# A change to a kernel

A Trainium2 kernel in Tile for eight cores. Each change is traced through the code before it is run; then its result is given, and at the end why.

## The inputs

From the reference program:

~~~python
kernel_name = 'mk_adj_resnorm_d1_adj_r2_5a28fe'
_drawn_inputs = setup_float32
def setup_float32(seed: int=0):
    np.random.seed(seed)
    _w = jnp.asarray
    def _rec_inputs():
        import jax
        import jax.numpy as jnp
        _gk = jax.random.key(0)
        x = 7.22e-05 + 1 * jax.random.normal(jax.random.fold_in(_gk, 1), (128, 128, 512), jnp.float32)
        _a = jax.random.bernoulli(jax.random.fold_in(_gk, 2), 0.125, (128, 128, 128))
        _a = jnp.logical_or(_a, jnp.swapaxes(_a, -1, -2))
        _a = jnp.logical_or(_a, jnp.eye(128, dtype=bool))
        _af = _a.astype(jnp.float32)
        _af = _af * jax.random.uniform(jax.random.fold_in(_gk, 3), (128, 128, 128), jnp.float32, 0.05, 4.42607)
        adj = _af
        return (x, adj)
    x, adj = _rec_inputs()
    def _L0_gnn_setup():
        import jax, jax.numpy as jnp
        import numpy as np
        NUM_HEADS = 16
        key = jax.random.key(0)
        ks = jax.random.split(key, 7)
        B, N, D = (16, 256, 512)
        return {'x': jax.random.normal(ks[0], (B, N, D), dtype=jnp.float32), 'spatial_encoding': jax.random.normal(ks[1], (B, N, N), dtype=jnp.float32), 'edge_encoding': jax.random.normal(ks[2], (B, N, N), dtype=jnp.float32), 'Wq': jax.random.normal(ks[3], (D, D), dtype=jnp.float32) * D ** (-0.5), 'Wk': jax.random.normal(ks[4], (D, D), dtype=jnp.float32) * D ** (-0.5), 'Wv': jax.random.normal(ks[5], (D, D), dtype=jnp.float32) * D ** (-0.5), 'Wo': jax.random.normal(ks[6], (D, D), dtype=jnp.float32) * D ** (-0.5)}
    _L0_gnn_all = _L0_gnn_setup()
    _L0_gnn_in = {k: v for k, v in _L0_gnn_all.items() if k in ('Wq', 'Wk', 'Wv', 'Wo')}
    del _L0_gnn_all
    return {'x': x, 'adj': adj, 'L0_gnn_Wq': _L0_gnn_in['Wq'], 'L0_gnn_Wk': _L0_gnn_in['Wk'], 'L0_gnn_Wv': _L0_gnn_in['Wv'], 'L0_gnn_Wo': _L0_gnn_in['Wo']}
def setup_float32(seed=0):
    import zlib
    import numpy as np
    out = dict(_drawn_inputs(seed))
    spreads = {}
    factors = {}
    for name, (base, spread) in spreads.items():
        noise = np.random.default_rng([zlib.crc32(name.encode()), seed]).standard_normal(out[name].shape)
        drawn = base * np.exp(spread * noise) if base else spread * noise
        out[name] = jnp.asarray(drawn.astype(out[name].dtype))
    for name, factor in factors.items():
        out[name] = (out[name] * factor).astype(out[name].dtype)
    return out
def setup_inputs():
    return {k: jnp.asarray(v).astype(jnp.bfloat16) for k, v in setup_float32(0).items()}
~~~

## The kernel

This version passes the check below.

~~~python
from concourse import mybir, bass
from concourse.masks import make_identity
from concourse.libnrt import PhysicalAddress, get_dma_mask_from_physical, logical_to_physical_core_id
ACT = mybir.ActivationFunctionType
ALU = mybir.AluOpType
BF = mybir.dt.bfloat16
F32 = mybir.dt.float32
POOL, SP = mybir.EngineType.Pool, mybir.EngineType.SP
NB, N, D, H, HD = 16, 128, 512, 16, 32
XG = (1, 1, 2, 4, 8)
BIG = 1e30
NSPLIT = 4
SENT = [[0, 1, 2, 3], [4, 5], [6, 7]] + [[b] for b in range(8, 16)]
NL = 8
def input_shard_spec():
    return {
        "x": (("core_a", "core_b", "hbm"), None, None),
        "adj": (("core_a", "core_b", "hbm"), None, None),
    }
def kernel(tc, ins, outs):
    nc = tc.nc
    out = outs[0]
    recv = nc.dram_tensor("recv_y", [8, NB, N, D], BF)
    with (
        tc.sbuf_pool(name="const", bufs=1) as const,
        tc.sbuf_pool(name="work", bufs=2) as work,
        tc.sbuf_pool(name="small", bufs=3) as small,
        tc.psum_pool(name="ps", bufs=1) as ps,
    ):
        nc.scalar.preload_act_table_set("natural_log_exp_and_others")
        wt = {k: const.tile([128, 4, D], BF, name=f"wt_{k}") for k in ("q", "k", "v", "o")}
        xT = [const.tile([128, 4, n * N], BF, name=f"xT{i}") for i, n in enumerate(XG)]
        x_sb = const.tile([128, NB, D], BF, name="x_sb")
        adj = const.tile([128, NB, N], BF, name="adj")
        xt_of = []
        for i, n in enumerate(XG):
            xt_of += [(xT[i], k) for k in range(n)]
        def load_xt(i):
            b0 = sum(XG[:i])
            nc.sync.dma_start_transpose(xT[i][:], ins["x"][b0:b0 + XG[i]].rearrange("b n d -> (b n) d"))
        def load_wt(k):
            nc.sync.dma_start_transpose(wt[k][:], ins[f"L0_gnn_W{k}"][:, :])
        def load_adj(lo, hi):
            nc.sync.dma_start(out=adj[:, lo:hi, :], in_=ins["adj"][lo:hi].rearrange("b n m -> n b m"))
        def load_x(lo, hi):
            nc.sync.dma_start(out=x_sb[:, lo:hi, :], in_=ins["x"][lo:hi].rearrange("b n d -> n b d"))
        load_x(0, 1)
        load_wt("q")
        load_wt("k")
        load_xt(1)
        load_adj(0, 2)
        load_wt("v")
        load_xt(2)
        load_adj(2, 4)
        load_wt("o")
        load_xt(3)
        load_x(1, 2)
        load_xt(4)
        load_adj(4, NB)
        load_x(2, NB)
        idf = const.tile([128, 128], F32, name="idf")
        make_identity(nc, idf[:])
        idb = const.tile([128, 128], BF, name="idb")
        nc.vector.tensor_copy(idb[:], idf[:])
        turn = [0]
        def psw(shape, dt, name, tag=None):
            if tag is None:
                turn[0] += 1
                tag = f"w{turn[0] % 3}"
            return ps.tile(shape, dt, name=name, tag=tag)
        v_tiles = [const.tile([128, H, HD + 1], BF, name=f"v{k}") for k in range(2)]
        for v in v_tiles:
            nc.gpsimd.memset(v[:, :, HD:HD + 1], 1.0)
        proj = {}
        def project_qk(b, name):
            xt, i = xt_of[b]
            p = psw([128, 4, N], F32, "pp")
            for c in range(4):
                for dk in range(4):
                    nc.tensor.matmul(p[:, c, :], lhsT=wt[name][:, dk, c * 128:(c + 1) * 128], rhs=xt[:, dk, i * N:(i + 1) * N], start=dk == 0, stop=dk == 3)
            t = proj[name, b] = work.tile([128, 4, N], BF, name=f"{name}T")
            if name == "q":
                nc.scalar.mul(t[:], p[:], 0.5 * D ** -0.5)
            else:
                nc.scalar.copy(t[:], p[:])
        def project_v(b, evict=True):
            xt, i = xt_of[b]
            p = psw([128, D], F32, "pp")
            for dk in range(4):
                nc.tensor.matmul(p[:], lhsT=xt[:, dk, i * N:(i + 1) * N], rhs=wt["v"][:, dk, :], start=dk == 0, stop=dk == 3)
            proj["v", b] = p
            if evict:
                evict_v(b)
        def evict_v(b):
            p = proj["v", b]
            nc.scalar.copy(v_tiles[b % 2][:, :, 0:HD], p[:].rearrange("p (h d) -> p h d", h=H))
        mhalf = const.tile([128, 1], F32, name="mhalf")
        nc.gpsimd.memset(mhalf[:], -0.5)
        eps = const.tile([128, 1], F32, name="eps")
        nc.gpsimd.memset(eps[:], 1e-5)
        ys = {}
        def head(s):
            return 4 * (s % 4) + s // 4
        class Batch:
            def __init__(self, b):
                self.b = b
            def scores(self):
                qT, kT = proj["q", self.b], proj["k", self.b]
                self.S = [ps.tile([128, 4, N], F32, name=f"S{j}", tag=f"S{j}") for j in range(4)]
                for c in range(4):
                    for j in range(4):
                        r = slice(32 * j, 32 * j + 32)
                        nc.tensor.matmul(self.S[j][:, c, :], lhsT=qT[r, c, :], rhs=kT[r, c, :], start=True, stop=True, tile_position=(32 * j, 0))
                self.nm = small.tile([128, H], F32, name="nm")
                self.P = work.tile([128, H, N], BF, name="P")
                self.na = [None, None]
            def bias_max(self, lo, hi):
                for s in range(lo, hi):
                    if s % 8 == 0:
                        self.na[s // 8] = work.tile([128, 8, N], F32, name=f"na{s // 8}")
                    nc.vector.tensor_tensor_reduce(out=self.na[s // 8][:, s % 8, :], in0=self.S[s // 4][:, s % 4, :], in1=adj[:, self.b, :], scale=-2.0, scalar=3e38, op0=ALU.add, op1=ALU.min, accum_out=self.nm[:, s:s + 1])
            def shift(self, lo, hi, eng=None):
                na = self.na[lo // 8][:, lo % 8:lo % 8 + hi - lo, :]
                (eng or nc.gpsimd).tensor_tensor(na, na, self.nm[:, lo:hi].unsqueeze(2).to_broadcast([128, hi - lo, N]), op=ALU.subtract)
            def expo(self, lo, hi):
                nc.scalar.activation(self.P[:, lo:hi, :], self.na[lo // 8][:, lo % 8:lo % 8 + hi - lo, :], ACT.Exp, scale=-1.0)
            def zero_rows(self):
                self.zb = small.tile([128, H], F32, name="zb")
                nc.gpsimd.tensor_scalar(self.zb[:], self.nm[:], 0.0, BIG, op0=ALU.is_equal, op1=ALU.mult)
            def p_transpose(self, half, tag=None):
                if half == 0:
                    self.PT = work.tile([128, H, N], BF, name="PT")
                    self.o_sb = work.tile([128, H, HD], BF, name="o_sb")
                    self.po = [None, None]
                    self.pt = [None, None]
                p = self.pt[half] = psw([128, 8, N], BF, "ptp", tag)
                for s in range(8):
                    nc.tensor.transpose(p[:, s, :], self.P[:, 8 * half + s, :], idb[:])
            def p_evict(self, half, copy, lo=0, hi=8):
                copy(self.PT[:, 8 * half + lo:8 * half + hi, :], self.pt[half][:, lo:hi, :])
            def pv(self, half, tag=None):
                v = v_tiles[self.b % 2]
                po = self.po[half] = psw([128, 8, HD + 1], F32, "po", tag)
                for s in range(8):
                    nc.tensor.matmul(po[:, s, :], lhsT=self.PT[:, 8 * half + s, :], rhs=v[:, head(8 * half + s), :], start=True, stop=True)
            def norm_steps(self, half):
                t = small.tile([128, 8], F32, name="t")
                den = small.tile([128, 8], F32, name="den")
                def test():
                    nc.vector.scalar_tensor_tensor(t[:], self.po[half][:, :, HD], -127.998, self.zb[:, 8 * half:8 * half + 8], op0=ALU.add, op1=ALU.mult)
                def recip():
                    nc.vector.reciprocal(den[:], self.po[half][:, :, HD])
                def guard():
                    nc.vector.scalar_tensor_tensor(den[:], t[:], 0.0, den[:], op0=ALU.is_le, op1=ALU.mult)
                def scale():
                    ov = self.o_sb[:].rearrange("p (c j) d -> p j c d", j=4)
                    nc.vector.tensor_tensor(
                        ov[:, 2 * half:2 * half + 2], self.po[half][:, :, 0:HD].rearrange("p (j c) d -> p j c d", j=2),
                        den[:].rearrange("p (j c) -> p j c", j=2).unsqueeze(3).to_broadcast([128, 2, 4, HD]), op=ALU.mult)
                return [test, recip, guard, scale]
            def o_transpose(self, tag=None):
                pt = self.ot = psw([128, 4, N], BF, "otp", tag)
                of = self.o_sb[:].rearrange("p h d -> p (h d)")
                for c in range(4):
                    nc.tensor.transpose(pt[:, c, :], of[:, c * 128:(c + 1) * 128], idb[:])
            def o_transpose_halves(self, tags, copies):
                of = self.o_sb[:].rearrange("p h d -> p (h d)")
                self.oT = work.tile([128, 4, N], BF, name="oT")
                pts = [psw([128, 2, N], BF, "otp", tag) for tag in tags]
                for c in range(4):
                    nc.tensor.transpose(pts[c // 2][:, c % 2, :], of[:, c * 128:(c + 1) * 128], idb[:])
                for k in range(2):
                    copies[k](self.oT[:, 2 * k:2 * k + 2, :], pts[k][:])
            def o_evict(self, copies=(nc.scalar.copy,)):
                self.oT = work.tile([128, 4, N], BF, name="oT")
                w = 4 // len(copies)
                for k, copy in enumerate(copies):
                    copy(self.oT[:, w * k:w * k + w, :], self.ot[:, w * k:w * k + w, :])
            def residual(self, tag="py"):
                self.on_pe = True
                self.py = ps.tile([128, D], F32, name="py", tag=tag)
                nc.tensor.matmul(self.py[:], lhsT=idb[:], rhs=x_sb[:, self.b, :], start=True, stop=False)
            def project_o(self, on_pe, lo=0, hi=4):
                if on_pe is False:
                    self.on_pe = False
                    self.py = ps.tile([128, D], F32, name="py", tag="py")
                py = self.py
                for c in range(lo, hi):
                    nc.tensor.matmul(py[:], lhsT=self.oT[:, c, :], rhs=wt["o"][:, c, :], start=c == 0 and not self.on_pe, stop=c == 3)
                self.z = py
            def z_evict(self):
                if not self.on_pe:
                    z = self.z = work.tile([128, D], F32, name="z", bufs=3)
                    nc.scalar.copy(z[:], self.py[:])
            def z_add(self):
                if not self.on_pe:
                    nc.gpsimd.tensor_tensor(self.z[:], self.z[:], x_sb[:, self.b, :], op=ALU.add)
            def stats(self):
                self.st = small.tile([128, 6], F32, name="st")
                nc.vector.bn_stats(self.st[:], self.z[:])
            def aggr(self):
                self.mv = small.tile([128, 2], F32, name="mv")
                nc.vector.bn_aggr(self.mv[:], self.st[:])
            def var_eps(self):
                self.ve = small.tile([128, 1], F32, name="ve")
                nc.vector.tensor_scalar_add(self.ve[:], self.mv[:, 1:2], 1e-5)
            def rstd(self):
                rs = self.rs = small.tile([128, 2], F32, name="rs")
                nc.gpsimd.tensor_tensor(rs[:, 0:1], self.ve[:], mhalf[:], op=ALU.pow)
                nc.gpsimd.tensor_scalar(rs[:, 1:2], self.mv[:, 0:1], -1.0, rs[:, 0:1], op0=ALU.mult, op1=ALU.mult)
            def neg_mean(self):
                self.nmu = small.tile([128, 1], F32, name="nmu")
                nc.vector.tensor_scalar(self.nmu[:], self.mv[:, 0:1], -1.0, None, op0=ALU.mult)
            def log_var(self):
                self.lv = small.tile([128, 1], F32, name="lv")
                nc.scalar.activation(self.lv[:], self.mv[:, 1:2], ACT.Ln, bias=eps[:])
            def rstd_late(self):
                rs = self.rs = small.tile([128, 2], F32, name="rs")
                nc.scalar.activation(rs[:, 0:1], self.lv[:], ACT.Exp, scale=-0.5)
            def bias_late(self):
                nc.scalar.activation(self.rs[:, 1:2], self.nmu[:], ACT.Copy, scale=self.rs[:, 0:1])
            def residual_half(self, k, tag):
                if k == 0:
                    self.pyh = [None, None]
                p = self.pyh[k] = ps.tile([128, D // 2], F32, name="pyh", tag=tag)
                nc.tensor.matmul(p[:], lhsT=idb[:], rhs=x_sb[:, self.b, k * 256:k * 256 + 256], start=True, stop=False)
            def project_half(self, k):
                for c in range(4):
                    nc.tensor.matmul(self.pyh[k][:], lhsT=self.oT[:, c, :], rhs=wt["o"][:, c, k * 256:k * 256 + 256], start=False, stop=c == 3)
            def stats_half(self, k):
                if k == 0:
                    self.st = small.tile([128, 2, 6], F32, name="sth")
                nc.vector.bn_stats(self.st[:, k, :], self.pyh[k][:])
            def apply_halves(self):
                y = const.tile([128, D], BF, name=f"y{self.b}")
                nc.vector.tensor_scalar(y[:, 0:256], self.pyh[0][:], self.mv[:, 0:1], self.rs[:, 0:1], op0=ALU.subtract, op1=ALU.mult)
                nc.scalar.activation(y[:, 256:512], self.pyh[1][:], ACT.Identity, bias=self.rs[:, 1:2], scale=self.rs[:, 0:1])
                ys[self.b] = y
            def center_apply_halves(self):
                y = const.tile([128, D], BF, name=f"y{self.b}")
                zc = work.tile([128, D // 2], F32, name="zc")
                nc.vector.tensor_scalar(zc[:], self.pyh[1][:], self.mv[:, 0:1], None, op0=ALU.subtract)
                nc.vector.tensor_scalar(y[:, 0:256], self.pyh[0][:], self.mv[:, 0:1], self.rs[:, 0:1], op0=ALU.subtract, op1=ALU.mult)
                nc.scalar.activation(y[:, 256:512], zc[:], ACT.Copy, scale=self.rs[:, 0:1])
                ys[self.b] = y
            def apply(self):
                y = self.y = const.tile([128, D], BF, name=f"y{self.b}")
                nc.scalar.activation(y[:], self.z[:], ACT.Identity, bias=self.rs[:, 1:2], scale=self.rs[:, 0:1])
                ys[self.b] = y
        land = const.tile([128, NL, 7, D], BF, name="land")
        sem_of = {b: k for k, bs in enumerate(SENT) for b in bs}
        def parts(b):
            return [(1, 6, sem_of[b]), (6, 8, len(SENT) + b - (NB - NSPLIT))] if b >= NB - NSPLIT else [(1, 8, sem_of[b])]
        def landing(b, lo, hi):
            return recv[lo:hi, b] if b < NB - NL else land[:, b - (NB - NL), lo - 1:hi - 1, :]
        def send(cc, bs):
            for arm in tc.SwitchCoreId([POOL, SP], n=256):
                rank = arm.logical % 8
                root = logical_to_physical_core_id(arm.logical - rank, arm.node_id_4)
                if rank == 0:
                    if bs[0] == 0:
                        cc.wait_entry_barrier(synchronizes=[recv[:], land[:]])
                    for b in bs:
                        group = SENT[sem_of[b]]
                        nc.sync.dma_start(out=out[b], in_=ys[b][:])
                        rows = out[:].rearrange("(r b) n d -> b r n d", b=NB)[b]
                        for lo, hi, sem in parts(b):
                            engines = [get_dma_mask_from_physical(logical_to_physical_core_id(arm.logical + r, arm.node_id_4), root) for r in range(lo, hi)]
                            here = landing(b, lo, hi)
                            if b == group[0]:
                                cc.wait_inc(cc.sems[sem], len(group) * sum(bin(m).count("1") for m in engines), acquire=[landing(k, lo, hi) for k in group])
                            if b < NB - NL:
                                nc.sync.dma_start(
                                    out=rows[lo:hi].rearrange("r n d -> r (n d)").rearrange("r (q e) -> q r e", q=16),
                                    in_=here.rearrange("r n d -> r (n d)").rearrange("r (q e) -> q r e", q=16),
                                )
                            else:
                                nc.sync.dma_start(out=rows[lo:hi].rearrange("r n d -> n r d"), in_=here)
                else:
                    pa = PhysicalAddress.from_phys(root, node_id=arm.node_id_4)
                    mask = get_dma_mask_from_physical(int(arm) % 128, root)
                    for b in bs:
                        (sem,) = [sem for lo, hi, sem in parts(b) if lo <= rank < hi]
                        there = recv[rank, b] if b < NB - NL else land[:, b - (NB - NL), rank - 1, :]
                        cc.remote_dma(there, ys[b][:], remote_sem=cc.sems[sem], pid=pa.pnc, routing_id=pa.rid, dma_engine_mask=mask)
        def period(p, cc):
            cur = Batch(p)
            B[p] = cur
            p1 = B.get(p - 1)
            p2 = B.get(p - 2)
            p3 = B.get(p - 3)
            p4 = B.get(p - 4)
            cur.scores()
            if p2:
                p2.o_transpose()
            cur.bias_max(0, 4)
            if p1:
                p1.p_transpose(0)
                p1.expo(8, 16)
                p1.p_evict(0, nc.vector.tensor_copy)
            if p2:
                p2.o_evict()
            cur.bias_max(4, 8)
            cur.shift(0, 8)
            project_qk(p + 1, "q")
            if p1:
                p1.p_transpose(1)
                p1.p_evict(1, nc.scalar.copy)
            project_qk(p + 1, "k")
            if p4:
                p4.apply()
            if p1:
                p1.pv(0)
                p1.pv(1)
            cur.bias_max(8, NB)
            catch_up = p == NB - 2
            if p3:
                p3.stats()
            if catch_up:
                send(cc, [p - 4])
                p3.aggr()
                p3.var_eps()
                p3.rstd()
            cur.shift(8, 16)
            cur.zero_rows()
            cur.expo(0, 8)
            if p4 and not catch_up and SENT[sem_of[p - 4]][-1] == p - 4:
                send(cc, SENT[sem_of[p - 4]])
            if catch_up:
                p2.residual()
                p3.apply()
                send(cc, [p - 3])
            if p2:
                p2.project_o(catch_up)
                p2.z_evict()
                p2.z_add()
            n0, n1 = (p1.norm_steps(0), p1.norm_steps(1)) if p1 else ([], [])
            for k in range(4):
                if p1:
                    n0[k]()
                    n1[k]()
                if p3 and not catch_up:
                    if k == 0:
                        p3.aggr()
                    if k == 1:
                        p3.var_eps()
            if p3 and not catch_up:
                p3.rstd()
            project_v(p)
            if catch_up:
                p2.stats()
        def first_periods():
            dve, act = nc.vector.tensor_copy, nc.scalar.copy
            b0, b1, b2, b3 = [Batch(b) for b in range(4)]
            for b in (b0, b1, b2, b3):
                B[b.b] = b
            project_qk(0, "q")
            project_qk(0, "k")
            project_qk(1, "q")
            b0.scores()
            b0.bias_max(0, 8)
            b0.shift(0, 8)
            project_qk(1, "k")
            project_v(0)
            b0.bias_max(8, 16)
            b0.shift(8, 16)
            b0.zero_rows()
            project_qk(2, "q")
            b1.scores()
            b0.expo(0, 8)
            b1.bias_max(0, 8)
            b1.shift(0, 8)
            project_qk(2, "k")
            b0.expo(8, 16)
            project_v(1)
            b0.p_transpose(0)
            b0.p_transpose(1)
            b0.p_evict(1, act)
            b1.bias_max(8, 16)
            b1.shift(8, 16)
            b1.zero_rows()
            b0.p_evict(0, dve)
            b2.scores()
            b1.expo(0, 8)
            project_qk(3, "q")
            b0.pv(0, "py")
            b0.pv(1)
            b1.expo(8, 16)
            project_qk(3, "k")
            n0, n1 = b0.norm_steps(0), b0.norm_steps(1)
            b2.bias_max(0, 6)
            for k in range(4):
                n0[k]()
                n1[k]()
                if k < 2:
                    b2.bias_max(k + 6, k + 7)
            b2.shift(0, 8)
            b1.p_transpose(0)
            b1.p_evict(0, dve)
            b1.p_transpose(1, "py")
            b0.o_transpose()
            b1.p_evict(1, act)
            b0.o_evict()
            project_v(2)
            b2.bias_max(8, 16)
            b2.shift(8, 16)
            b2.zero_rows()
            b1.pv(0)
            b1.pv(1)
            b2.expo(0, 8)
            b0.project_o(False, 0, 2)
            b3.scores()
            n0, n1 = b1.norm_steps(0), b1.norm_steps(1)
            for k in range(4):
                n0[k]()
                n1[k]()
                b3.bias_max(k, k + 1)
            b0.project_o(None, 2, 4)
            b0.z_evict()
            b3.bias_max(4, 8)
            b3.shift(0, 8)
            b0.z_add()
            project_qk(4, "q")
            b2.p_transpose(0)
            b2.p_evict(0, dve)
            b2.expo(8, 16)
            b1.o_transpose()
            b1.o_evict()
            project_qk(4, "k")
            b2.p_transpose(1)
            b2.p_evict(1, act)
            b1.project_o(False)
            b1.z_evict()
            b2.pv(0)
            b2.pv(1)
            b3.bias_max(8, 16)
            b3.shift(8, 16)
            b3.zero_rows()
            b3.expo(0, 8)
            b1.z_add()
            n0, n1 = b2.norm_steps(0), b2.norm_steps(1)
            for k in range(4):
                n0[k]()
                n1[k]()
            b0.stats()
            b0.aggr()
            b0.var_eps()
            b0.rstd()
            project_v(3)
        def keep_warm(n, tag):
            p = psw([128, 8, N], BF, "warm", tag)
            for c in range(n):
                nc.tensor.transpose(p[:, c % 8, :], idb[:], idb[:])
        def last_period(cc):
            dve, act = nc.vector.tensor_copy, nc.scalar.copy
            b15 = B[NB - 1] = Batch(NB - 1)
            b14, b13, b12 = (B[NB - k] for k in range(2, 5))
            b15.scores()
            b14.p_transpose(0)
            t_a = f"w{turn[0] % 3}"
            b15.bias_max(0, 2)
            b12.aggr()
            b14.p_evict(0, act)
            b12.log_var()
            b12.rstd_late()
            b14.expo(8, 16)
            b15.bias_max(2, 3)
            b12.neg_mean()
            b13.o_transpose()
            t_b = f"w{turn[0] % 3}"
            b15.bias_max(3, 4)
            b15.shift(0, 4)
            b13.o_evict((dve,))
            b12.bias_late()
            b12.apply()
            b15.bias_max(4, 8)
            b15.shift(4, 8)
            project_v(NB - 1, evict=False)
            t_c = f"w{turn[0] % 3}"
            b13.residual(t_b)
            b13.project_o(True)
            b14.p_transpose(1, "S0")
            evict_v(NB - 1)
            b15.bias_max(8, 12)
            b15.shift(8, 12)
            b15.bias_max(12, 16)
            b15.shift(12, 16)
            b15.zero_rows()
            send(cc, [NB - 4])
            b14.p_evict(1, dve)
            b14.pv(0, t_a)
            keep_warm(4, "py")
            b14.pv(1, "S1")
            b15.expo(0, 8)
            b13.stats()
            n0, n1 = b14.norm_steps(0), b14.norm_steps(1)
            n0[0]()
            b13.aggr()
            n1[0]()
            n0[1]()
            n1[1]()
            n0[2]()
            b13.neg_mean()
            n1[2]()
            n0[3]()
            n1[3]()
            keep_warm(6, "py")
            b14.residual_half(0, "py")
            b14.residual_half(1, t_c)
            b15.p_transpose(0, "S2")
            b13.log_var()
            b15.expo(8, 16)
            b13.rstd_late()
            b13.bias_late()
            b15.p_evict(0, dve)
            b14.o_transpose(t_a)
            b15.p_transpose(1, "S3")
            b14.o_evict((dve,))
            b13.apply()
            b15.p_evict(1, act)
            b15.pv(0, "S0")
            b14.project_half(0)
            b14.project_half(1)
            b15.pv(1, "S1")
            b15.residual_half(0, "S3")
            b15.residual_half(1, t_b)
            n0, n1 = b15.norm_steps(0), b15.norm_steps(1)
            for k in range(4):
                n0[k]()
            b14.stats_half(0)
            b14.stats_half(1)
            n1[0]()
            b14.aggr()
            n1[1]()
            b14.neg_mean()
            n1[2]()
            n1[3]()
            b14.log_var()
            b14.rstd_late()
            b14.bias_late()
            b14.apply_halves()
            keep_warm(8, "S2")
            b15.o_transpose_halves(("S0", t_a), (dve, act))
            keep_warm(2, "S2")
            for k in range(2):
                b15.project_half(k)
                b15.stats_half(k)
            b15.aggr()
            b15.log_var()
            b15.rstd_late()
            b15.center_apply_halves()
            send(cc, [NB - 3, NB - 2, NB - 1])
        B = {}
        engines = {mybir.EngineType.PE, mybir.EngineType.DVE, mybir.EngineType.Activation, POOL}
        with tc.manual_schedule(engines=engines):
            for k in range(3):
                p = psw([128, 8, N], BF, "warm")
                for c in range(8):
                    nc.tensor.transpose(p[:, c, :], idb[:], idb[:])
            p = psw([128, 4, N], BF, "xtp")
            for c in range(4):
                nc.tensor.transpose(p[:, c, :], x_sb[:, 0, c * 128:(c + 1) * 128], idb[:])
            nc.vector.tensor_copy(xT[0][:], p[:])
            first_periods()
            with tc.collective(replica_groups=[list(range(8))], shared_outs=[recv[:], land[:]], sems=len(SENT) + NSPLIT) as cc:
                for p in range(4, NB - 1):
                    period(p, cc)
                last_period(cc)
~~~

## The check

Each version is built for the chip and then run in the instruction-level simulator with its race detector on. The run must end, and the outputs must be finite and agree with the reference within bounds. A version can fail by a data race, a semaphore race, a deadlock, NaN or inf, wrong values, a read of memory that it has not written, or a refusal by the build. The simulator fills memory that was never written with NaN and refuses most reads of bytes that still belong to an earlier tile. Tile gives a tile its slot at its first write; tiles of one tag take their slots in the order in which the code first writes them, while other ready work may be reordered; a deadlock over slots is found when the kernel is built.

## Change 1, to the kernel above

~~~diff
--- before.py
+++ after.py
@@ -9,7 +9,7 @@
 NB, N, D, H, HD = 16, 128, 512, 16, 32
 XG = (1, 1, 2, 4, 8)
 BIG = 1e30
-NSPLIT = 4
+NSPLIT = 6
 SENT = [[0, 1, 2, 3], [4, 5], [6, 7]] + [[b] for b in range(8, 16)]
 NL = 8
 def input_shard_spec():
@@ -62,6 +62,8 @@
         make_identity(nc, idf[:])
         idb = const.tile([128, 128], BF, name="idb")
         nc.vector.tensor_copy(idb[:], idf[:])
+        ind = const.tile([8, 8, N], BF, name="ind")
+        nc.gpsimd.tensor_scalar(ind[:], idf[0:8, 0:8].unsqueeze(2).to_broadcast([8, 8, N]), -1.0, None, op0=ALU.mult)
         turn = [0]
         def psw(shape, dt, name, tag=None):
             if tag is None:
@@ -83,9 +85,9 @@
                 nc.scalar.mul(t[:], p[:], 0.5 * D ** -0.5)
             else:
                 nc.scalar.copy(t[:], p[:])
-        def project_v(b, evict=True):
+        def project_v(b, evict=True, tag=None):
             xt, i = xt_of[b]
-            p = psw([128, D], F32, "pp")
+            p = psw([128, D], F32, "pp", tag)
             for dk in range(4):
                 nc.tensor.matmul(p[:], lhsT=xt[:, dk, i * N:(i + 1) * N], rhs=wt["v"][:, dk, :], start=dk == 0, stop=dk == 3)
             proj["v", b] = p
@@ -114,6 +116,35 @@
                 self.nm = small.tile([128, H], F32, name="nm")
                 self.P = work.tile([128, H, N], BF, name="P")
                 self.na = [None, None]
+            def scores_wide(self):
+                qT, kT = proj["q", self.b], proj["k", self.b]
+                self.S = [ps.tile([128, 4, N], F32, name=f"S{j}", tag=f"S{j}") for j in range(4)]
+                for c in range(4):
+                    for j in range(4):
+                        r = slice(32 * j, 32 * j + 32)
+                        nc.tensor.matmul(self.S[j][:, c, :], lhsT=qT[r, c, :], rhs=kT[r, c, :], start=c == 0, stop=False, tile_position=(32 * j, 0))
+                self.nm = small.tile([128, H], BF, name="nmb")
+                self.P = work.tile([128, H, N], BF, name="P")
+            def add_adj(self, j, start=False):
+                nc.tensor.matmul(self.S[j][:], lhsT=idb[:], rhs=adj[:, self.b, :].unsqueeze(1).to_broadcast([128, 4, N]), start=start, stop=not start)
+            def row_max(self, j):
+                nc.vector.tensor_reduce(out=self.nm[:, 4 * j:4 * j + 4], in_=self.S[j][:], op=ALU.max, axis=mybir.AxisListType.X)
+            def sub_max(self, half, tag):
+                qT, kT = proj["q", self.b], proj["k", self.b]
+                p = psw([8, N], BF, "nmt", tag)
+                nc.tensor.transpose(p[:], self.nm[:, 8 * half:8 * half + 8], idb[:])
+                for k in range(2):
+                    self.add_adj(2 * half + k, True)
+                for c in range(4):
+                    for j in (2 * half, 2 * half + 1):
+                        r = slice(32 * j, 32 * j + 32)
+                        nc.tensor.matmul(self.S[j][:, c, :], lhsT=qT[r, c, :], rhs=kT[r, c, :], start=False, stop=False, tile_position=(32 * j, 0))
+                t = small.tile([8, N], BF, name="nmT")
+                nc.vector.tensor_copy(t[:], p[:])
+                for k in range(2):
+                    nc.tensor.matmul(self.S[2 * half + k][:], lhsT=t[:], rhs=ind[:, 4 * k:4 * k + 4, :], start=False, stop=True)
+            def expo_wide(self, j):
+                nc.scalar.activation(self.P[:, 4 * j:4 * j + 4, :], self.S[j][:], ACT.Exp, scale=2.0)
             def bias_max(self, lo, hi):
                 for s in range(lo, hi):
                     if s % 8 == 0:
@@ -455,43 +486,42 @@
             dve, act = nc.vector.tensor_copy, nc.scalar.copy
             b15 = B[NB - 1] = Batch(NB - 1)
             b14, b13, b12 = (B[NB - k] for k in range(2, 5))
-            b15.scores()
+            b15.scores_wide()
+            b15.add_adj(0)
+            b15.add_adj(1)
             b14.p_transpose(0)
             t_a = f"w{turn[0] % 3}"
-            b15.bias_max(0, 2)
+            b15.add_adj(2)
+            b15.add_adj(3)
+            b15.row_max(0)
+            b15.row_max(1)
             b12.aggr()
+            b12.var_eps()
+            b12.rstd()
             b14.p_evict(0, act)
-            b12.log_var()
-            b12.rstd_late()
             b14.expo(8, 16)
-            b15.bias_max(2, 3)
-            b12.neg_mean()
             b13.o_transpose()
             t_b = f"w{turn[0] % 3}"
-            b15.bias_max(3, 4)
-            b15.shift(0, 4)
+            t_c = f"w{(turn[0] + 1) % 3}"
             b13.o_evict((dve,))
-            b12.bias_late()
-            b12.apply()
-            b15.bias_max(4, 8)
-            b15.shift(4, 8)
-            project_v(NB - 1, evict=False)
-            t_c = f"w{turn[0] % 3}"
+            b15.sub_max(0, t_c)
+            b15.row_max(2)
+            b15.row_max(3)
             b13.residual(t_b)
             b13.project_o(True)
-            b14.p_transpose(1, "S0")
-            evict_v(NB - 1)
-            b15.bias_max(8, 12)
-            b15.shift(8, 12)
-            b15.bias_max(12, 16)
-            b15.shift(12, 16)
+            b15.expo_wide(0)
+            b15.expo_wide(1)
+            b14.p_transpose(1, t_a)
+            b12.apply()
             b15.zero_rows()
             send(cc, [NB - 4])
+            b15.sub_max(1, t_c)
+            b15.expo_wide(2)
+            b15.expo_wide(3)
             b14.p_evict(1, dve)
-            b14.pv(0, t_a)
-            keep_warm(4, "py")
+            b14.pv(0, "S0")
             b14.pv(1, "S1")
-            b15.expo(0, 8)
+            project_v(NB - 1, tag=t_c)
             b13.stats()
             n0, n1 = b14.norm_steps(0), b14.norm_steps(1)
             n0[0]()
@@ -500,25 +530,21 @@
             n0[1]()
             n1[1]()
             n0[2]()
-            b13.neg_mean()
+            b13.var_eps()
             n1[2]()
             n0[3]()
             n1[3]()
-            keep_warm(6, "py")
+            b13.rstd()
+            b15.p_transpose(0, t_a)
             b14.residual_half(0, "py")
-            b14.residual_half(1, t_c)
-            b15.p_transpose(0, "S2")
-            b13.log_var()
-            b15.expo(8, 16)
-            b13.rstd_late()
-            b13.bias_late()
+            b14.residual_half(1, "S2")
             b15.p_evict(0, dve)
-            b14.o_transpose(t_a)
+            b14.o_transpose("S0")
             b15.p_transpose(1, "S3")
             b14.o_evict((dve,))
             b13.apply()
             b15.p_evict(1, act)
-            b15.pv(0, "S0")
+            b15.pv(0, t_c)
             b14.project_half(0)
             b14.project_half(1)
             b15.pv(1, "S1")
@@ -539,9 +565,8 @@
             b14.rstd_late()
             b14.bias_late()
             b14.apply_halves()
-            keep_warm(8, "S2")
+            keep_warm(8, t_a)
             b15.o_transpose_halves(("S0", t_a), (dve, act))
-            keep_warm(2, "S2")
             for k in range(2):
                 b15.project_half(k)
                 b15.stats_half(k)
~~~

### Trace

1. Hunks in order.
 - `NSPLIT = 6`: changes `parts(b)` for b = 10 and 11, and the count `sems=len(SENT) + NSPLIT`.
 - `ind`: new const tile [8, 8, 128] bf16, written on Pool.
 - `project_v` gains a tag.
 - New methods: `scores_wide`, `add_adj`, `row_max`, `sub_max`, `expo_wide`. They touch PSUM S0 to S3, one w tag, the small tags `nmb` and `nmT`, and P.
 - `last_period`: batch 15 uses the wide path. Batches 12 and 13 use `var_eps` and `rstd`. The tags of `pv`, `p_transpose`, `residual_half`, `o_transpose` and `keep_warm` move.

2. Semaphores. `SENT` has 3 + 8 = 11 groups, so `sems` is 17. For b = 10 the parts are (1, 6, 5) and (6, 8, 11); for b = 15 they are (1, 6, 10) and (6, 8, 16). The indices are distinct and below 17. Ranks 6 and 7 find exactly one `sem` through `lo <= rank < hi`, and the root waits for the engine bits of the same ranks. Every b from 10 up is a group of one, so `b == group[0]` makes both waits. No increment can meet another part's wait.

3. `ind`. `make_identity` writes `idf` before the Pool op reads `idf[0:8, 0:8]`. Both operands are SBUF, so Pool is legal. The value is ind[p, s, n] = -1 where p = s, else 0, exact in bf16. With lhsT = t [8, 128] and rhs = `ind[:, 4*k:4*k+4, :]`, out[q, s, n] = -t[4k+s, q] = -nm[q, 8·half + 4k + s]. That matches bank S[2·half+k], whose row maxima are `nm` columns 8·half+4k to +3. Output is 512 fp32, one bank.

4. Arithmetic. The old path forms -2(S + adj), subtracts its row minimum and takes exp of the negative. The new path forms S + adj - max and takes exp with `scale=2.0`: the same number. Rounding the max to bf16 gives one common factor per row and head, which the denominator column of `v` cancels. The zero-row test needs max exactly 0 and a denominator above 127.998; the diagonal adj is at least 0.05 before rounding, so ordinary rows do not approach a uniform distribution. Values agree.

5. Do the accumulate bits work in `scores_wide`? For c = 0 the start flag clears the whole bank of S[j] and writes columns 0 to 127. For c = 1, 2, 3 the bits are clear, so the matmuls overwrite. `add_adj(j)` then finds all 512 bits set and adds. The PSUM page states this per-bank clearing, and each j has its own bank, so no start clears a neighbour's sum. In `sub_max`, `add_adj(..., True)` starts the bank over 512 columns, the score matmuls add at every c, and the `ind` matmul adds with `stop=True`. The sum is complete before `expo_wide`.

6. Is `nm` written before each read? `row_max(0)` and `row_max(1)` write columns 0 to 7 before `sub_max(0)` transposes them. `row_max(2)` and `(3)` write 8 to 15 before `zero_rows` and `sub_max(1)`. The transpose has bf16 input and output, and [128, 8] becomes [8, 128] at even run lengths. The S overwrite by `add_adj` follows the `row_max` read; Tile orders it. `tensor_reduce` with max into bf16 rounds a selection and accumulates no sum; whether a builder check objects cannot be seen in the printed lines.

7. Row tiles. The Trainium skill's PSUM page says two TensorE writes from different row tiles of one tiling mode into one bank × quadrant collide. The four score tiles of one c go to four banks. `add_adj` has K = 128 and occupies every row group, so it shares rows with each score tile. What of the `ind` matmul with K = 8 and no `tile_position`? In `sub_max(1)` the last score writes to S2 and S3 come from rows 64 and 96, while t starts at row 0. If that K = 8 matmul ran as a 32-row tile, it could overlap them. The printed lines do not give the default tile, and the skill does not say what order holds between tiling modes. In time, the `ind` matmul also waits for the DVE copy of p, issued after the transpose, while eight score matmuls and two adj matmuls run. This stays a possible B, not a certain one.

8. Slots, w tags. Let T be the turn after period 14. Its last three psw calls are `pv(0)`, `pv(1)` and `project_v`, so t_a follows pv(0), t_b follows pv(1) and t_c follows `project_v(14)`; all are read before `last_period`.
 - t_a: b14.pt[0] (evicted by ACT), b14.pt[1] (evicted by DVE), b15.pt[0] (evicted by DVE), warm, then the second half of `o_transpose_halves`.
 - t_b: b13.ot, b13.py (read by `stats` and `apply`), then b15.pyh[1].
 - t_c: nmt of half 0, nmt of half 1 (both copied by DVE), v of batch 15 (evicted inside `project_v`), then b15.po[0].
 Every last read precedes the next first write in code order.

9. Slots, S tags and `py`.
 - S0: scores until `expo_wide(0)`, b14.po[0] until its norm, b14.ot until `o_evict`, then the halves.
 - S1: scores, b14.po[1], b15.po[1].
 - S2: scores until `expo_wide(2)`, then b14.pyh[1] to the end of `apply_halves`; the removed `keep_warm(2, "S2")` takes no needed write with it.
 - S3: scores, b15.pt[1] until the ACT eviction, b15.pyh[0].
 - `py`: b12.py until `b12.apply`, then b14.pyh[0].
 No tile is read after its successor's first write, so no slot cycle arises.

10. Engine order under the manual schedule. ACT runs b14's expo before PE's `p_transpose(1)`; `expo_wide(0)` follows the PE work it reads. DVE copies t after row_max(0), (1) and `o_evict`, none of which waits on a later PE instruction. On Pool, `b12.rstd` precedes the send of batch 12 and feeds `b12.apply`, which is coded before it. `b13.rstd` comes after that send; the root may wait there for its peers, but peers do not wait for that Pool work. No cycle.

11. Removed blocks. Batches 12 and 13 lose `log_var`, `neg_mean`, `rstd_late` and `bias_late`. Their `rs` columns 0 and 1 now both come from `rstd`, which reads `ve` from `var_eps`, itself after `aggr`. Batch 15 no longer writes `na`, and no `expo` or `shift` on b15 remains. `evict=False` is gone, so `v_tiles[1]` is filled before `b15.pv`. Its former reader, b13's pv, was in period 14.

12. Space: `ind` adds 2 KiB per partition, and `nmb` and `nmT` under 1 KiB. Large tiles sum to about 181,000 bytes against 208 KiB, so no refusal for space.

13. Forecast: slots, bits, semaphores and values close. The riskiest new access is the K = 8 accumulation into S2 and S3 from row 0, left open by the unseen default tile; the copy `nc.vector.tensor_copy(t[:], p[:])` that it waits on delays it but is not an order with the score matmuls. Second is the bf16 max output. Neither is certain, and a pass is the likelier result.

Verdict before the run: it passes the check (chance of passing: 70 in 100).

### Result

The version failed with a data race.

~~~text
concourse.bass_interp.WorkerRaceCondition: Worker process crashed during simulation: 1 (exit code 1), 2 (exit code 1), 3 (exit code 1), 4 (exit code 1), 5 (exit code 1), 6 (exit code 1), 7 (exit code 1), 8 (exit code 1)
Worker 1 raised bass_rust.PsumBankConflict: PSUM bank conflict (core 0): PE WRITE(S1_6478) and the earlier PE WRITE(S1_6478) both use PSUM bank 4, partitions 0-31, and nothing orders them: the earlier instruction is PE instruction #2872 and engine PE is only synchronized with PE instructions through #2852. PSUM collision: two Tensor Engine matmuls from different row tiles (stationary operands at SBUF partitions 32 and 0, tiling mode 32x128) write the same PSUM bank quadrant (partitions 0-127 and 0-127) without ordering. The PE array runs different row tiles of one tiling mode concurrently; on  [cut]
Prior Instruction I-6543 :  PE Matmult out=[dt.float32@S1_6478_set+384:[[512, 128], [1, 128]]] in=[dt.bfloat16@kT_5635_set+16768:[[512, 32], [1, 128]], dt.bfloat16@qT_5606_set+16768:[[512, 32], [1, 128]]] start_tensor_calc=False stop_tensor_calc=False tile_size=(32, 128) tile_position=(32, 0) ldweights=False  layer=timed_kernel
Current Instruction I-6547 :  PE Matmult out=[dt.float32@S1_6478_set:[[512, 128], [1, 512]]] in=[dt.bfloat16@ind_139_set+512:[[1024, 8], [1, 512]], dt.bfloat16@nmT_6544_set:[[128, 8], [1, 128]]] start_tensor_calc=False stop_tensor_calc=True tile_size=(32, 128) tile_position=(0, 0) ldweights=False  update:S[PE_88]++1 layer=timed_kernel
Prior Instruction Traceback:
File "kernel.py", line 593, in kernel
last_period(cc)
File "kernel.py", line 507, in last_period
b15.sub_max(0, t_c)
File "kernel.py", line 141, in sub_max
nc.tensor.matmul(self.S[j][:, c, :], lhsT=qT[r, c, :], rhs=kT[r, c, :], start=False, stop=False, tile_position=(32 
~~~

## Trying a fix

Step 7 found this fault. The message fills in its unseen default: the `ind` matmul I-6547 is a (32, 128) tile at (0, 0), and I-6543 wrote S1 from (32, 0). `sub_max(1)` has it on S2 and S3. The contraction must span 128 rows, as in `add_adj`.

~~~diff
--- before.py
+++ after.py
@@ -63,6 +63,6 @@
         idb = const.tile([128, 128], BF, name="idb")
         nc.vector.tensor_copy(idb[:], idf[:])
-        ind = const.tile([8, 8, N], BF, name="ind")
-        nc.gpsimd.tensor_scalar(ind[:], idf[0:8, 0:8].unsqueeze(2).to_broadcast([8, 8, N]), -1.0, None, op0=ALU.mult)
+        ind = const.tile([128, 8, N], BF, name="ind")
+        nc.gpsimd.tensor_scalar(ind[:], idf[:, 0:8].unsqueeze(2).to_broadcast([128, 8, N]), -1.0, None, op0=ALU.mult)
         turn = [0]
         def psw(shape, dt, name, tag=None):
@@ -140,6 +140,7 @@
                         r = slice(32 * j, 32 * j + 32)
                         nc.tensor.matmul(self.S[j][:, c, :], lhsT=qT[r, c, :], rhs=kT[r, c, :], start=False, stop=False, tile_position=(32 * j, 0))
-                t = small.tile([8, N], BF, name="nmT")
-                nc.vector.tensor_copy(t[:], p[:])
+                t = small.tile([128, N], BF, name="nmT")
+                nc.vector.memset(t[:], 0.0)
+                nc.vector.tensor_copy(t[0:8, :], p[:])
                 for k in range(2):
                     nc.tensor.matmul(self.S[2 * half + k][:], lhsT=t[:], rhs=ind[:, 4 * k:4 * k + 4, :], start=False, stop=True)
~~~

Both operands of the `ind` matmul now have 128 partitions, so it occupies every row group in both halves. `add_adj` already followed and preceded row-tiled writes to S1 without a report. Rows 8 to 127 are zero in both operands, so the sums stay the same. Bytes per partition do not grow. The `memset` precedes the copy on VectorE and adds no cycle. What remains is a later fault that the first one hid, such as a value bound. Chance of passing: 82 in 100.

The patched version passed the check.

The pass confirms that a 128-row contraction, with zeros in rows 8 to 127 of `t` and `ind`, ends the conflict in both halves and keeps the values within bounds; the patched version was not run on a chip. This cures the fault. It costs two `memset` calls on VectorE and gives up no part of the change. "The contraction must span 128 rows" is too strong: a wait covering the last score writes would also order them.

## Why change 1 failed

By the Trainium skill's page "TensorE: Matmul & The Clock Gate", the operands' start partition sets the tile row, and tiles in different row groups run concurrently. A bank × quadrant shared by row tiles of one tiling mode then needs an order between their writes. Before the change, each S bank took scores from row tile j alone and `adj` was added on VectorE, so no second row tile of the same 32-row mode wrote there. Whether this pair overlaps in time on a chip was not measured.

The trace in hindsight. Step 7 asked the right question and left it open: "The printed lines do not give the default tile". The tile row follows the operands' start partition in strips of 32 rows; `t = small.tile([8, N], BF, name="nmT")` starts at 0 and fits one strip, the same 32-row mode as the scores. Step 7 looked only at `sub_max(1)`, but `sub_max(0)` meets the fault first, in S1. S0 is safe there, since its scores come from row 0 too.

Its remark on timing, that the adj and score matmuls run while the copy is awaited, does not rule out the race: nothing keeps the wait from being met before those scores finish. Step 13 saw that the copy gives no order with the scores, yet forecast a pass.

The second risk named, the bf16 max output, did not come about: the patched version keeps `nmb` in BF and passes.

Step 10 says of Pool that "the root may wait there for its peers". That is wrong, though it does not bear on the fault: `cc.wait_inc` here only declares the count and holds no engine, and what waits is the later read of the acquired buffer, a `nc.sync.dma_start`. Its conclusion of no cycle stands.

Step 1's list for `NSPLIT = 6` is incomplete: in `parts(b)` the second semaphore index of b = 12 to 15 also moves up by two, from 11 to 14 to 13 to 16. Step 2 uses the new indices, so its conclusion holds.

To carry over. When a matmul with 32 or fewer contraction rows is added to a bank that 32-row tiles accumulate into, compare start partitions, and check that any wait between them covers the last of those tile writes, not merely an earlier instruction.
